# A change to a kernel

A Trainium2 kernel in Tile for eight cores. Each change is traced through the code before it is run; then its result is given, and at the end why.

## The inputs

From the reference program:

~~~python
kernel_name = 'mk_adj_preln_d2_adj_128_641b36'
def setup_float32(seed: int = 0):
    np.random.seed(seed)
    _w = jnp.asarray
    def _rec_inputs():
        import jax
        import jax.numpy as jnp
        _gk = jax.random.key(0)
        x = -0.003407 + 1.001 * jax.random.normal(jax.random.fold_in(_gk, 1), (3327, 128), jnp.float32)
        _a = jax.random.bernoulli(jax.random.fold_in(_gk, 2), 0.00961827, (3327, 3327))
        _a = jnp.logical_or(_a, jnp.swapaxes(_a, -1, -2))
        _a = jnp.logical_or(_a, jnp.eye(3327, dtype=bool))
        _af = _a.astype(jnp.float32)
        _af = _af * jax.random.uniform(jax.random.fold_in(_gk, 3), (3327, 3327), jnp.float32, 0.05, 1)
        adj = _af
        return x, adj
    x, adj = _rec_inputs()
    def _L0_gnn_setup():
        import jax, jax.numpy as jnp
        import numpy as np
        N = 1024
        IN_DIM = 128
        OUT_DIM = 128
        HEADS = 4
        def _gatv2_head(x, A_shape, w1, w2, a, Wlin):
            x1 = x @ w1
            x2 = x @ w2
            E = jax.nn.leaky_relu(x1[:, None, :] + x2[None, :, :], negative_slope=0.01)
            s = E @ a
            s = jnp.tanh(s / 8.0) * 8.0
            s = jnp.exp(s) * A_shape
            s = s / jnp.sum(s, axis=-1, keepdims=True)
            out = s @ x @ Wlin.T
            return jax.nn.leaky_relu(out, negative_slope=0.01)
        key = jax.random.key(0)
        ks = jax.random.split(key, 7)
        x = jax.random.normal(ks[0], (N, IN_DIM), dtype=jnp.float32)
        A_shape = jax.random.uniform(ks[1], (N, N), dtype=jnp.float32)
        w1 = jax.random.normal(ks[2], (HEADS, IN_DIM, OUT_DIM), dtype=jnp.float32)
        w2 = jax.random.normal(ks[3], (HEADS, IN_DIM, OUT_DIM), dtype=jnp.float32)
        a = jax.random.normal(ks[4], (HEADS, OUT_DIM), dtype=jnp.float32)
        Wlin = jax.random.normal(ks[5], (HEADS, OUT_DIM, IN_DIM), dtype=jnp.float32) * (1.0 / np.sqrt(IN_DIM))
        w = jax.random.normal(ks[6], (OUT_DIM * HEADS, OUT_DIM), dtype=jnp.float32)
        return {'x': x, 'A_shape': A_shape, 'w1': w1, 'w2': w2, 'a': a, 'Wlin': Wlin, 'w': w}
    _L0_gnn_all = _L0_gnn_setup()
    _L0_gnn_in = {k: v for k, v in _L0_gnn_all.items() if k in ('w1', 'w2', 'a', 'Wlin', 'w', )}
    del _L0_gnn_all
    def _L1_gnn_setup():
        import jax, jax.numpy as jnp
        import numpy as np
        N = 8192
        IN_DIM = 128
        OUT_DIM = 128
        EDGE_P = 0.002
        key = jax.random.key(0)
        k1, k2, k3, k4 = jax.random.split(key, 4)
        H = jax.random.normal(k1, (N, IN_DIM), dtype=jnp.float32)
        A = (jax.random.uniform(k2, (N, N)) < EDGE_P).astype(jnp.float32)
        limit = np.sqrt(6.0 / (IN_DIM + OUT_DIM)).astype(np.float32)
        W = jax.random.uniform(k3, (OUT_DIM, IN_DIM), minval=-limit, maxval=limit, dtype=jnp.float32)
        bound = 1.0 / np.sqrt(IN_DIM)
        b = jax.random.uniform(k4, (OUT_DIM,), minval=-bound, maxval=bound, dtype=jnp.float32)
        return {'H': H, 'A': A, 'W': W, 'b': b}
    _L1_gnn_all = _L1_gnn_setup()
    _L1_gnn_in = {k: v for k, v in _L1_gnn_all.items() if k in ('W', 'b', )}
    del _L1_gnn_all
    return {
        "x": x,
        "adj": adj,
        "L0_gnn_w1": _L0_gnn_in["w1"],
        "L0_gnn_w2": _L0_gnn_in["w2"],
        "L0_gnn_a": _L0_gnn_in["a"],
        "L0_gnn_Wlin": _L0_gnn_in["Wlin"],
        "L0_gnn_w": _L0_gnn_in["w"],
        "L1_gnn_W": _L1_gnn_in["W"],
        "L1_gnn_b": _L1_gnn_in["b"],
    }
def setup_inputs():
    return {k: jnp.asarray(v).astype(jnp.bfloat16) for k, v in setup_float32(0).items()}
~~~

## The kernel

This version passes the check below.

~~~python
import numpy as np
import ml_dtypes
import concourse.bass as bass
from concourse import mybir
dt = mybir.dt
OP = mybir.AluOpType
AF = mybir.ActivationFunctionType
E = mybir.EngineType
BF = dt.bfloat16
F32 = dt.float32
PSUM = bass.MemoryType.PSUM
N = 3327
D = 128
H = 4
C = 104
NB = 32
R = 416
RT = 4
NP = 13
EPS = 1e-5
ALPHA = 0.01
SEG = 13
NSEG = 8
CAP = 64
NF = 56
WX = H * D
HB = D + 2
ZE = 3 * D + 2
HW = RT * HB + RT * H
def input_shard_spec():
    return {}
def bc(ap, axis, n):
    ap = ap.unsqueeze(axis)
    shape = list(ap.shape)
    shape[axis] = n
    return ap.broadcast_to(shape)
def kernel(tc, ins, outs):
    nc = tc.nc
    x, adj = ins["x"], ins["adj"]
    out = outs[0]
    pid = nc.partition_id()
    start = nc.snap(pid * R - ((pid + 7) // 8), min_val=0, max_val=N - R)
    ident_d = nc.inline_tensor(np.eye(128).astype(ml_dtypes.bfloat16), name="ident_c")
    wt = np.zeros((C, 248), np.float32)
    for p in range(C):
        wt[p, 120 + p // SEG] = 2.0 ** (p % SEG)
    wt_d = nc.inline_tensor(wt.astype(ml_dtypes.bfloat16), name="wt_c")
    mkd = nc.dram_tensor("mkd", [2 * NP * NB, NSEG * 16], F32)
    x1d = nc.dram_tensor("x1d", [R, WX], BF)
    p1d = nc.dram_tensor("p1d", [R, NB * H], BF)
    lst = nc.dram_tensor("lst", [NP, 2, NB * 2 * CAP], BF)
    with tc.tile_pool(name="keep", bufs=1) as K:
        ident = K.tile([128, 128], BF, name="ident")
        AT = K.tile([C, RT, 8, R], BF, name="AT")
        HG = K.tile([128, 8, HW], BF, name="HG")
        hTo = K.tile([128, R], BF, name="hTo")
        xo = K.tile([C, RT, D], BF, name="xo")
        w1 = K.tile([128, H, D], BF, name="w1")
        w2 = K.tile([128, H, D], BF, name="w2")
        aT = K.tile([128, H], BF, name="aT")
        a2 = K.tile([128, H, 4, 4, 2, H], BF, name="a2")
        wlT = K.tile([128, H, D], BF, name="wlT")
        wo = K.tile([128, H, D], BF, name="wo")
        wgT = K.tile([128, D], BF, name="wgT")
        brow = K.tile([1, D], BF, name="brow")
        ones = K.tile([128, 128], BF, name="ones")
        onef = K.tile([128, 1], F32, name="onef")
        dinv = K.tile([C, RT], F32, name="dinv")
        nnz = K.tile([1, 1], F32, name="nnz")
        flag = K.tile([1, 1], dt.int32, name="flag")
        cnt = K.tile([128, 2 * 4], F32, name="cnt")
        prow = K.tile([128, 1], F32, name="prow")
        idk = K.tile([128, 128], F32, name="idk")
        numT = K.tile([128, H, R], BF, name="numT")
        identf = K.tile([128, 128], F32, name="identf")
        dinvB = K.tile([128, R], F32, name="dinvB")
        xn = K.tile([C, RT, D], F32, name="xn")
        zs = K.tile([128, RT * D + 2], BF, name="zs")
        za = K.tile([128, 8, ZE], BF, name="za")
        mh = K.tile([C, RT], F32, name="mh")
        Q = dict(ident=ident, ones=ones, xo=xo, wlT=wlT, wo=wo, wgT=wgT, brow=brow, dinv=dinv, numT=numT, xn=xn, zs=zs, mh=mh)
        with tc.tile_pool(name="xsp", bufs=1) as X, tc.tile_pool(name="lst", bufs=1) as Z:
            XS = [X.tile([128, RT, 8, WX], BF, name=f"xs{v}") for v in range(2)]
            OH0 = X.tile([128, NB, 2, CAP], BF, name="OH0")
            PL = [X.tile([128, 2, NB, H], BF, name=f"pl{v}") for v in range(2)]
            with tc.manual_schedule(engines={E.PE, E.Activation, E.DVE, E.Pool, E.SP}):
                ed = Edges(tc, Z, locals())
                with (tc.tile_pool(name="pro", bufs=1) as P,
                      tc.tile_pool(name="prop", bufs=2, space=PSUM) as PP):
                    prologue(tc, ins, start, P, PP, ed, locals())
                edge_scores(tc, ed, locals())
        fl = nc.values_load(flag[0:1, 0:1], min_val=0, max_val=1)
        with tc.If(fl != 0, label="dense"):
            dense_scores(tc, ident, AT, HG, hTo, w1, w2, aT, numT, Q)
            send_ahead(tc, za, zs)
        layer_tail(tc, out, ident, identf, AT, dinvB, xn, zs, za)
def zcol(t):
    return t * D + (ZE - 3 * D) * (t == RT - 1)
def row_tile(nc, P, psum, Q, t):
    i = slice(t * C, t * C + C)
    G = {}
    def tile(shape, d, name):
        return P.tile(shape, d, name="rt_" + name)
    def heads():
        G["po"] = psum([128, H, C], F32)
        for h in range(H):
            nc.tensor.matmul(G["po"][:, h, :], Q["wlT"][:, h, :], Q["numT"][:, h, i], start=True, stop=True)
    def leaky():
        zl = tile([128, H, C], F32, "zl")
        G["lh"] = tile([128, H, C], BF, "lh")
        nc.scalar.mul(zl[:], G["po"][:], ALPHA)
        nc.vector.tensor_tensor(G["lh"][:], G["po"][:], zl[:], OP.max)
    def concat():
        G["px"] = psum([C, D], F32)
        for h in range(H):
            nc.tensor.matmul(G["px"][:], G["lh"][:, h, :], Q["wo"][:, h, :], start=(h == 0), stop=(h == H - 1))
    def stats():
        xn = Q["xn"][:, t, :]
        st, mv = tile([C, 6], F32, "st"), tile([C, 2], F32, "mv")
        ve, rs, nm = [tile([C, 1], F32, n) for n in ("ve", "rs", "nm")]
        G.update(rs=rs, nm=nm)
        nc.vector.tensor_tensor(xn, G["px"][:], Q["xo"][:, t, :], OP.add)
        nc.vector.bn_stats(st[:], xn)
        nc.vector.bn_aggr(mv[:], st[:])
        nc.vector.tensor_scalar(ve[:], mv[:, 1:2], EPS, None, OP.add)
        nc.gpsimd.tensor_tensor(rs[:], ve[:], Q["mh"][:, 0:1], OP.pow)
        nc.vector.scalar_tensor_tensor(nm[:], mv[:, 0:1], -1.0, rs[:], OP.mult, OP.mult)
    def norm():
        G["h2"] = tile([C, D], BF, "h2")
        nc.scalar.activation(G["h2"][:], Q["xn"][:, t, :], AF.Relu, bias=G["nm"][:], scale=G["rs"][:])
    def turn():
        ps = psum([128, C], BF)
        G["h2T"] = tile([128, C], BF, "h2T")
        nc.tensor.transpose(ps[:], G["h2"][:], Q["ident"][0:C, 0:C])
        nc.vector.tensor_copy(G["h2T"][:], ps[:])
    def out():
        ph = psum([C, D], F32)
        nc.tensor.matmul(ph[:], G["h2T"][:], Q["wgT"][:], start=True, stop=False)
        nc.tensor.matmul(ph[:], Q["ones"][0:1, 0:C], Q["brow"][:], start=False, stop=True)
        nc.scalar.activation(Q["zs"][0:C, zcol(t):zcol(t) + D], ph[:], AF.Copy, scale=Q["dinv"][:, t:t + 1])
    return [(0.0, heads), (0.3, leaky), (2.2, concat), (2.4, stats), (4.6, norm), (6.2, turn), (7.6, out)]
def hrow(HG, b, n=D):
    t, r = b // 8, b % 8
    return HG[0:C, r, t * HB:t * HB + n]
def first(b):
    return (b % 8) * R + (b // 8) * C
def lin_in(nc, PL, p1d, ip):
    for w in range(2):
        a = ip * 32 + w * 16
        nc.sync.dma_start(out=PL[ip % 2][C:C + 16, w].rearrange("p b h -> p (b h)"), in_=p1d[a:a + 16, :])
def x_rows(nc, XS, x1d, ip, g):
    for w in range(2):
        a = ip * 32 + w * 16
        nc.sync.dma_start(out=XS[w][C:C + 16, g, :, :], in_=bc(x1d[a:a + 16, :], 1, 8))
def prologue(tc, ins, start, P, PP, ed, v):
    nc = tc.nc
    x, adj = ins["x"], ins["adj"]
    (ident, AT, HG, hTo, xo, w1, w2, aT, a2, wlT, wo, wgT, brow, ones, onef, dinv, nnz, prow, idk, XS, PL, cnt) = [
        v[k] for k in "ident AT HG hTo xo w1 w2 aT a2 wlT wo wgT brow ones onef dinv nnz prow idk XS PL cnt".split()]
    identf, dinvB, zs, mh = v["identf"], v["dinvB"], v["zs"], v["mh"]
    mkd, x1d, p1d, OH0 = v["mkd"], v["x1d"], v["p1d"], v["OH0"]
    An = P.tile([C, RT, NB * C], BF, name="An")
    idle = P.tile([128, 640], BF, name="idle")
    nc.vector.memset(idle[:], 0.0)
    nc.vector.memset(An[:, :, R:R + 1], 0.0)
    rows = adj[bass.ds(start, R), :].rearrange("(t p) c -> p t c", p=C)
    wt = P.tile([C, 248], BF, name="wt")
    an = P.tile([H, D], BF, name="an")
    wln = P.tile([128, H + 1, D], BF, name="wln")
    nc.sync.dma_start(out=xo[:], in_=x[bass.ds(start, R), :].rearrange("(t p) d -> p t d", p=C))
    nc.scalar.dma_start(out=ident[:], in_=v["ident_d"][:, :])
    nc.scalar.dma_start(out=an[:], in_=ins["L0_gnn_a"][:, :])
    nc.sync.dma_start(out=An[:, :, 0:R], in_=rows[:, :, 0:R])
    nc.scalar.dma_start(out=w2[:], in_=ins["L0_gnn_w2"][:, :, :].rearrange("h d f -> d h f"))
    nc.scalar.dma_start(out=wt[:], in_=v["wt_d"][:, :])
    nc.sync.dma_start(out=An[:, :, R + 1:2 * R], in_=rows[:, :, R:2 * R - 1])
    for q in range(1, 4):
        nc.sync.dma_start(out=An[:, :, 2 * R * q:2 * R * (q + 1)], in_=rows[:, :, 2 * R * q - 1:2 * R * (q + 1) - 1])
    nc.sync.dma_start(out=w1[:], in_=ins["L0_gnn_w1"][:, :, :].rearrange("h d f -> d h f"))
    nc.sync.dma_start(out=wln[:, 0:H, :], in_=ins["L0_gnn_Wlin"][:, :, :].rearrange("h o d -> o h d"))
    nc.sync.dma_start(out=wln[:, H, :], in_=ins["L1_gnn_W"][:, :])
    nc.sync.dma_start(out=wo[:], in_=ins["L0_gnn_w"][:, :].rearrange("(h o) f -> o h f", o=D))
    nc.sync.dma_start(out=brow[:], in_=ins["L1_gnn_b"][:].unsqueeze(0))
    pay = P.tile([128, RT, WX], BF, name="pay")
    pah = P.tile([128, HW], BF, name="pah")
    nc.gpsimd.memset(pah[:], 1.0)
    nc.gpsimd.memset(a2[:], 0.0)
    nc.gpsimd.memset(zs[96:, :], 0.0)
    nc.gpsimd.memset(zs[0:96, 3 * D:ZE], 0.0)
    nc.gpsimd.iota(prow[:], [[0, 1]], base=0, channel_multiplier=1, allow_small_or_imprecise_dtypes=True)
    nc.gpsimd.iota(idk[:], [[1, 128]], base=0, channel_multiplier=0, allow_small_or_imprecise_dtypes=True)
    nc.vector.memset(ones[:], 1.0)
    nc.vector.memset(onef[:], 1.0)
    nc.vector.memset(cnt[:], 0.0)
    nc.vector.memset(mh[:], -0.5)
    nc.vector.memset(pay[96:, :, :], 0.0)
    nc.vector.tensor_scalar(idk[:], idk[:], float(2 ** SEG), None, OP.mult)
    def spin(n):
        for k in range(n):
            pw = PP.tile([128, 512], F32, name="px2")
            nc.tensor.matmul(pw[:], idle[:, 0:128], idle[:, 128:], start=True, stop=True)
    spin(6)
    ps = PP.tile([128, H], BF, name="ptr", tag="pt", bufs=3)
    nc.tensor.transpose(ps[:], an[:], ident[0:H, 0:H])
    nc.scalar.copy(aT[:], ps[:])
    spin(2)
    wa = P.tile([128, 2, H], BF, name="wa")
    def linear(u, w):
        ps = PP.tile([128, H, D], BF, name="ptr", tag="pt", bufs=3)
        for h in range(H):
            nc.tensor.transpose(ps[:, h, :], w[:, h, :], ident[:])
        wT = P.tile([128, H, D], BF, name="wT", bufs=2)
        nc.scalar.copy(wT[:], ps[:])
        if u:
            spin(2)
        pa = PP.tile([128, H], F32, name="pq", bufs=1)
        for h in range(H):
            nc.tensor.matmul(pa[:, h:h + 1], wT[:, h, :], aT[:, h:h + 1], start=True, stop=True)
        nc.scalar.mul(wa[:, u, :], pa[:], ALPHA)
    linear(1, w2)
    spin(1)
    st = P.tile([C, RT, 6], F32, name="st")
    mv = P.tile([C, RT, 2], F32, name="mv")
    rs, ve, nm = [P.tile([C, RT], F32, name=n) for n in ("rs", "ve", "nm")]
    ho = P.tile([C, RT, D], BF, name="ho")
    for t in range(RT):
        nc.vector.bn_stats(st[:, t, :], xo[:, t, :])
    for t in range(RT):
        nc.vector.bn_aggr(mv[:, t, :], st[:, t, :])
    nc.vector.tensor_scalar(ve[:], mv[:, :, 1], EPS, None, OP.add)
    nc.gpsimd.tensor_tensor(rs[:], ve[:], mh[:], OP.pow)
    nc.vector.scalar_tensor_tensor(nm[:], mv[:, :, 0], -1.0, rs[:], OP.mult, OP.mult)
    for t in range(RT):
        nc.vector.tensor_scalar(ho[:, t, :], xo[:, t, :], rs[:, t:t + 1], nm[:, t:t + 1], OP.mult, OP.add)
    nc.vector.tensor_scalar(ho[:], ho[:], 0.0, None, OP.max)
    nc.gpsimd.tensor_copy(pah[0:C, 0:RT * HB].rearrange("p (t d) -> p t d", d=HB)[:, :, 0:D], ho[:])
    mks = P.tile([128, 2, R], F32, name="mks")
    nzc = P.tile([C, 16], F32, name="nzc")
    pm = {}
    mk_of = {}
    def cols(q):
        r, half = q // 2, q % 2
        ps = PP.tile([C, 2, R], BF, name="pat", tag="pt", bufs=3)
        for k in range(2):
            for t in range(RT):
                c = first(16 * half + 8 * k + r)
                nc.tensor.transpose(ps[:, k, t * C:(t + 1) * C], An[:, t, c:c + C], ident[0:C, 0:C])
        dst = AT[:, 2 * half:2 * half + 2, r, :]
        if q % 4 == 3:
            nc.vector.tensor_copy(dst, ps[:])
        else:
            nc.scalar.copy(dst, ps[:])
        mk = mk_of[q] = P.tile([C, 2, R], BF, name="mk", bufs=6)
        nc.vector.tensor_scalar(mk[:], dst, 0.0, 0.0, OP.not_equal, OP.add, accum_out=nzc[:, q:q + 1])
    def masks(q):
        r, half = q // 2, q % 2
        if r == 0:
            pm[half] = PP.tile([128, R], F32, name="pm")
        for k in range(2):
            b = 8 * k + r
            o = 120 - 8 * b
            nc.tensor.matmul(pm[half][:], wt[:, o:o + 128], mk_of[q][:, k, :], start=(r == 0 and k == 0), stop=(r == 7 and k == 1))
        if r == 7:
            nc.vector.tensor_copy(mks[:, half, :], pm[half][:])
            mask_out(half, 0, 8)
    def mask_out(half, g0, g1):
        dst = bass.AP(mkd[:, :].tensor, (g0 * NB + half * 16) * NSEG * 16, [[16, 128], [NB * NSEG * 16, g1 - g0], [1, 16]])
        nc.sync.dma_start(out=dst, in_=mks[:, half, 16 * g0:16 * g1].rearrange("p (g i) -> p g i", i=16))
    x1 = P.tile([C, RT, WX], BF, name="x1")
    p1 = P.tile([C, RT, NB, H], BF, name="p1")
    def rows_t():
        ps = PP.tile([128, R], BF, name="ptr", tag="pt", bufs=3)
        for t in range(RT):
            nc.tensor.transpose(ps[:, t * C:(t + 1) * C], ho[:, t, :], ident[0:C, 0:C])
        nc.scalar.copy(hTo[:], ps[:])
    def lin_rows(u):
        pq = PP.tile([C, RT, H], F32, name="pq", bufs=1)
        for t in range(RT):
            nc.tensor.matmul(pq[:, t, :], hTo[:, t * C:(t + 1) * C], wa[:, u, :], start=True, stop=True)
        if u:
            nc.vector.tensor_copy(pah[0:C, RT * HB:], pq[:].rearrange("p t h -> p (t h)"))
        else:
            for t in range(RT):
                nc.vector.tensor_copy(p1[:, t, :, :], bc(pq[:, t, :], 1, NB))
            nc.sync.dma_start(out=p1d[:, :].rearrange("(t p) f -> p t f", p=C), in_=p1[:].rearrange("p t b h -> p t (b h)"))
    def x2_rows(t):
        pw = PP.tile([C, 512], F32, name="px2")
        nc.tensor.matmul(pw[:], hTo[:, t * C:(t + 1) * C], w2[:].rearrange("d h f -> d (h f)"), start=True, stop=True)
        if t % 2:
            nc.vector.tensor_copy(pay[0:C, t, :], pw[:])
        else:
            nc.scalar.copy(pay[0:C, t, :], pw[:])
    def x1_rows(t):
        pw = PP.tile([C, 512], F32, name="px2")
        nc.tensor.matmul(pw[:], hTo[:, t * C:(t + 1) * C], w1[:].rearrange("d h f -> d (h f)"), start=True, stop=True)
        nc.scalar.copy(x1[:, t, :], pw[:])
        if t == RT - 1:
            nc.sync.dma_start(out=x1d[:, :].rearrange("(t p) f -> p t f", p=C), in_=x1[:])
    LAG = 4
    for q in range(16 + LAG):
        if q < 16:
            cols(q)
        if q >= LAG:
            masks(q - LAG)
        if q == 3:
            rows_t()
        if q == 4:
            lin_rows(1)
        if q in (4, 5, 6, 7):
            x2_rows(q - 4)
    mk0, mk1 = ed.load([0]), ed.load([1])
    hold = P.tile([1, 1], F32, name="hold")
    linear(0, w1)
    for t in range(RT):
        x1_rows(t)
    lin_rows(0)
    for half in range(2):
        mask_out(half, 8, 2 * NP)
    with tc.collective(replica_groups=[list(range(8))], shared_outs=[XS[0][:], HG[:]], sems=RT + 1) as cc:
        def send(k):
            if k < RT:
                cc.remote_dma_broadcast_einops(XS[0][:, k], pay[:, k, :], remote_sem=cc.sems[k], repeat="R p f -> S p R f")
            else:
                cc.remote_dma_broadcast_einops(HG[:], pah[:], remote_sem=cc.sems[k], repeat="R p f -> S p R f")
        send(0)
        send(RT)
        nc.gpsimd.tensor_copy(hold[:], mk0[0:1, 0, 0:1])
        for k in range(1, RT):
            send(k)
        cc.wait_inc(cc.sems[0], 16, acquire=[XS[0][:, 0]])
        cc.wait_inc(cc.sems[RT], 16, acquire=[HG[:]])
        for k in range(1, RT):
            cc.wait_inc(cc.sems[k], 16, acquire=[XS[0][:, k]])
    def group0(b0, b1):
        for lo, hi, k in ((0, C, 0), (C, 128, 1)):
            nc.sync.dma_start(out=OH0[lo:hi, b0:b1].rearrange("p b v s -> p (b v s)"),
                              in_=ed.lst[0, k, b0 * 2 * CAP:b1 * 2 * CAP].partition_broadcast(hi - lo))
    def x_copy(k):
        nc.sync.dma_start(out=XS[1][0:C, k, :, :], in_=XS[0][0:C, k, :, :])
        x_rows(nc, XS, x1d, 0, k)
    x_copy(0)
    lin_in(nc, PL, p1d, 0)
    x_copy(1)
    for h in range(H):
        for k in range(4):
            nc.gpsimd.tensor_copy(a2[:, h, k, k, :, h], aT[:, h:h + 1].broadcast_to([128, 2]))
    ops, more = ed.compact("a", [0], mk0), ed.compact("b", [1], mk1)
    for k in range(len(ops) - 1):
        ops[k][1]()
        if 8 <= k:
            more.pop(0)[1]()
    nc.vector.tensor_copy(identf[:], ident[:])
    group0(0, 8)
    group0(8, 16)
    x_copy(2)
    group0(16, 24)
    x_copy(3)
    group0(24, 32)
    pdr = PP.tile([1, R], F32, name="pq", bufs=1)
    for b in range(NB):
        nc.tensor.matmul(pdr[:], ones[0:C, 0:1], AT[:, b // 8, b % 8, :], start=(b == 0), stop=(b == NB - 1))
    dgr = P.tile([1, R], F32, name="dgr")
    nc.scalar.copy(dgr[:], pdr[:])
    ps = PP.tile([128, (H + 1) * D], BF, name="ptr", tag="pt", bufs=3)
    for k in range(H + 1):
        nc.tensor.transpose(ps[:, k * D:(k + 1) * D], wln[:, k, :], ident[:])
    nc.scalar.copy(wlT[:].rearrange("p h d -> p (h d)"), ps[:, 0:H * D])
    nc.scalar.copy(wgT[:], ps[:, H * D:])
    pdeg = PP.tile([C, RT], F32, name="pm")
    for t in range(RT):
        nc.tensor.matmul(pdeg[:, t:t + 1], dgr[:, t * C:(t + 1) * C], onef[0:1], start=True, stop=True)
    nz1 = P.tile([C, 1], F32, name="nz1")
    nc.vector.reduce_sum(nz1[:], nzc[:], axis=mybir.AxisListType.X)
    pnz = PP.tile([1, 1], F32, name="pm")
    nc.tensor.matmul(pnz[:], nz1[:], onef[0:C], start=True, stop=True)
    nc.vector.tensor_copy(nnz[:], pnz[:])
    for u in range(2):
        for w in range(2):
            nc.vector.tensor_copy(PL[u][0:C, w].rearrange("p (t r) h -> p t r h", r=8),
                                  HG[0:C, :, RT * HB:].rearrange("p r (t h) -> p t r h", h=H))
    dg, pos, dp = [P.tile([C, RT], F32, name=n) for n in ("dg", "pos", "dp")]
    nc.vector.tensor_scalar(dg[:], pdeg[:], 1.0, None, OP.add)
    nc.vector.tensor_scalar(pos[:], dg[:], 0.0, None, OP.is_gt)
    nc.vector.tensor_tensor(dg[:], dg[:], pos[:], OP.mult)
    nc.vector.tensor_scalar(dp[:], pos[:], -1.0, 1.0, OP.mult, OP.add)
    nc.vector.tensor_tensor(dg[:], dg[:], dp[:], OP.add)
    nc.gpsimd.tensor_tensor(dp[:], dg[:], mh[:], OP.pow)
    nc.vector.tensor_tensor(dinv[:], dp[:], pos[:], OP.mult)
    ops[-1][1]()
    for _, op in more:
        op()
    d4 = P.tile([C, RT, 128], F32, name="d4")
    for t in range(RT):
        nc.vector.tensor_copy(d4[:, t, :], dinv[:, t:t + 1].broadcast_to([C, 128]))
    pdb = PP.tile([128, R], F32, name="pm")
    for t in range(RT):
        nc.tensor.matmul(pdb[:, t * C:(t + 1) * C], d4[:, t, :], identf[0:C, 0:C], start=True, stop=True)
    nc.scalar.copy(dinvB[:], pdb[:])
    for k in range(9):
        pw = PP.tile([128, 512], F32, name="px2")
        nc.tensor.matmul(pw[:], ed.ls[:, 0].rearrange("p v s -> p (v s)"), idle[:, 128:], start=True, stop=True)
class Edges:
    def __init__(self, tc, P, v):
        self.nc, self.P = tc.nc, P
        self.mkd, self.lst, self.idk, self.cnt = [v[k] for k in "mkd lst idk cnt".split()]
    @staticmethod
    def room(tl):
        return 2 if tl == [1] else len(tl)
    def load(self, tl):
        nc = self.nc
        n = self.room(tl)
        mk = self.P.tile([128, n, 128], F32, name="cmk%d" % n, bufs=2 if n == 1 else 1)
        for u, t in enumerate(tl):
            n = min(2, NP - 2 * t) * 64
            if n < 128:
                nc.vector.memset(mk[n:, u, :], 0.0)
            for q in range(n // 64):
                nc.sync.dma_start(out=mk[q * 64:q * 64 + 64, u, :],
                                  in_=self.mkd[128 * t + 64 * q:128 * t + 64 * q + 64, :].rearrange("(w b) m -> b w m", w=2))
        return mk[:, 0:len(tl)]
    def compact(self, key, tl, mk):
        nc, P = self.nc, self.P
        n = len(tl)
        i32 = dt.int32
        ops = []
        def TT(*a):
            ops.append((1, lambda: nc.vector.tensor_tensor(*a)))
        def TS(*a, **k):
            ops.append((1, lambda: nc.vector.tensor_scalar(*a, **k)))
        def STT(*a):
            ops.append((1, lambda: nc.vector.scalar_tensor_tensor(*a)))
        def CP(*a):
            ops.append((1, lambda: nc.vector.tensor_copy(*a)))
        def MAX(*a):
            ops.append((3, lambda: nc.vector.max(*a)))
        def REP(*a):
            ops.append((3, lambda: nc.vector.match_replace(*a)))
        def T(s, shape, d=F32):
            m = self.room(tl)
            return P.tile([128, m] + shape, d, name=s + key + str(m))[:, 0:n]
        F, CF, K2, d16, mf, p2, rem = [T(s, [NF]) for s in "F CF K2 d16 mf p2 rem".split()]
        ki, eb = T("ki", [NF], i32), T("eb", [NF], i32)
        Y, X2, FC = T("Y", [6, 16]), T("X2", [16]), T("FC", [CAP])
        ky = T("ky", [128])
        STT(ky[:], mk[:], 0.0, bc(self.idk[:], 1, n), OP.is_gt, OP.mult)
        TT(ky[:], ky[:], mk[:], OP.add)
        for r in range(NF // 8):
            for u in range(n):
                MAX(F[:, u, 8 * r:8 * r + 8], ky[:, u, :])
            if r + 1 < NF // 8:
                for u in range(n):
                    REP(ky[:, u, :], F[:, u, 8 * r:8 * r + 8], ky[:, u, :], 0.0)
        def split(key, ki, mf, d16):
            CP(ki, key)
            TS(ki, ki, 2 ** SEG - 1, None, OP.bitwise_and)
            CP(mf, ki)
            TT(d16, key, mf, OP.subtract)
            TS(d16, d16, 16.0 / 2 ** SEG, -126.0, OP.mult, OP.add)
        def top(mf, d16, eb, p2, code):
            TS(p2.bitcast(i32), mf.bitcast(i32), 0x7F800000, None, OP.bitwise_and)
            TS(eb, mf.bitcast(i32), 23, None, OP.logical_shift_right)
            TT(code, d16, eb, OP.add)
            STT(code, mf, 0.0, code, OP.is_gt, OP.mult)
        split(F[:], ki[:], mf[:], d16[:])
        top(mf[:], d16[:], eb[:], p2[:], CF[:])
        TT(rem[:], mf[:], p2[:], OP.subtract)
        TT(K2[:], F[:], p2[:], OP.subtract)
        STT(K2[:], rem[:], 0.0, K2[:], OP.is_gt, OP.mult)
        for u in range(n):
            MAX(X2[:, u, 0:8], K2[:, u, :])
        for u in range(n):
            REP(K2[:, u, :], X2[:, u, 0:8], K2[:, u, :], 0.0)
        for u in range(n):
            MAX(X2[:, u, 8:16], K2[:, u, :])
        mx, dx = T("mx", [2, 16]), T("dx", [16])
        px, ex = T("px", [16]), T("ex", [2, 16], i32)
        kx = T("kx", [16], i32)
        split(X2[:], kx[:], mx[:, :, 0, :], dx[:])
        for lv in range(5):
            m = mx[:, :, lv % 2, :]
            TS(px[:].bitcast(i32), m.bitcast(i32), 0x7F800000, None, OP.bitwise_and)
            TS(ex[:, :, lv % 2, :], m.bitcast(i32), 23, None, OP.logical_shift_right)
            if lv < 4:
                TT(mx[:, :, (lv + 1) % 2, :], m, px[:], OP.subtract)
            TT(Y[:, :, 1 + lv, :], dx[:], ex[:, :, lv % 2, :], OP.add)
            STT(Y[:, :, 1 + lv, :], m, 0.0, Y[:, :, 1 + lv, :], OP.is_gt, OP.mult)
        CP(FC[:, :, 0:40], CF[:, :, 0:40])
        CP(Y[:, :, 0, :], CF[:, :, 40:56])
        for r in range(3):
            for u in range(n):
                MAX(FC[:, u, 40 + 8 * r:48 + 8 * r], Y[:, u].rearrange("p a b -> p (a b)"))
            if r < 2:
                for u in range(n):
                    yv = Y[:, u].rearrange("p a b -> p (a b)")
                    REP(yv, FC[:, u, 40 + 8 * r:48 + 8 * r], yv, 0.0)
        ci, lo, sg = [T(s, [CAP], i32) for s in "ci lo sg".split()]
        ls, vd = T("ls", [2, CAP], BF), T("vd", [CAP], BF)
        self.ls = ls
        TS(ci[:], FC[:], 1.0, None, OP.subtract)
        TS(lo[:], ci[:], 15, None, OP.bitwise_and)
        TS(sg[:], ci[:], 8, None, OP.logical_shift_right)
        TS(ci[:], ci[:], 4, 15, OP.logical_shift_right, OP.bitwise_and)
        STT(ls[:, :, 0, :], sg[:], float(SEG), lo[:], OP.mult, OP.add)
        TS(ls[:, :, 1, :], ci[:], float(C), None, OP.add)
        def store():
            for u, t in enumerate(tl):
                for q in range(min(2, NP - 2 * t)):
                    nc.sync.dma_start(out=self.lst[2 * t + q].rearrange("v (p s) -> p v s", s=CAP),
                                      in_=ls[q * 64:q * 64 + 64, u, :, :])
        ops.append((1, store))
        for u, t in enumerate(tl):
            ops.append((1, lambda u=u, t=t: nc.vector.tensor_scalar(vd[:, u, :], FC[:, u, :], 0.5, 0.0, OP.is_gt, OP.add,
                                                                    accum_out=self.cnt[:, t:t + 1])))
        return ops
DVE_RELU = (7, 15)
def edge_scores(tc, ed, v):
    nc = tc.nc
    (AT, HG, a2, XS, PL, x1d, p1d, ident, prow, cnt, onef, nnz, flag, numT) = [
        v[k] for k in "AT HG a2 XS PL x1d p1d ident prow cnt onef nnz flag numT".split()]
    with (tc.tile_pool(name="em", bufs=1, reuse_waits="tile") as P,
          tc.tile_pool(name="ez", bufs=2, space=PSUM) as PZ,
          tc.tile_pool(name="eo", bufs=1, space=PSUM) as PO):
        ev = []
        def at(t, fn):
            ev.append((t, len(ev), fn))
        G = [dict() for _ in range(NP)]
        U = 16
        OHS = [v["OH0"], P.tile([128, NB, 2, CAP], BF, name="OH1")]
        OJS = [P.tile([128, NB, 128], BF, name=f"OJ{k}") for k in range(2)]
        def flat(ip):
            return OHS[ip % 2][:].rearrange("p b v s -> p (b v s)")
        def lists(ip):
            nc.sync.dma_start(out=flat(ip)[0:C], in_=ed.lst[ip, 0].partition_broadcast(C))
            nc.sync.dma_start(out=flat(ip)[C:], in_=ed.lst[ip, 1].partition_broadcast(128 - C))
        def onehot(ip):
            nc.vector.tensor_scalar(flat(ip), flat(ip), prow[:], None, OP.is_equal)
        def turned(ip):
            nc.sync.dma_start_transpose(out=OJS[ip % 2][:], in_=flat(ip))
        def rowis(ip):
            OI = G[ip]["OI"] = P.tile([128, 16, NB], BF, name="OI", bufs=2)
            nc.gpsimd.tensor_copy(OI[:], OJS[ip % 2][:, :, C:C + 16].rearrange("e b i -> e i b"))
        def linrows(ip):
            lin_in(nc, PL, p1d, ip)
        def xrows(ip, g):
            x_rows(nc, XS, x1d, ip, g)
        def z(ip, u):
            g, h = u // H, u % H
            OH = OHS[ip % 2]
            pz = G[ip]["z", u] = PZ.tile([128, 8, 2, CAP], F32, name="pz")
            for k in range(8):
                for w in range(2):
                    nc.tensor.matmul(pz[:, k, w, :], XS[w][0:C + 16, g, k, h * D:(h + 1) * D], OH[0:C + 16, 8 * g + k, w, :],
                                     start=True, stop=True)
        def relu(ip, u):
            Rt = G[ip]["R", u] = P.tile([128, 8, 128], BF, name="Rt", bufs=5)
            src = G[ip]["z", u][:].rearrange("p k v s -> p k (v s)")
            if u in DVE_RELU and ip > 1 and (ip, u) != (NP - 1, U - 1):
                nc.vector.tensor_scalar(Rt[:], src, 1.0 - ALPHA, 0.0, OP.mult, OP.max)
            else:
                nc.scalar.activation(Rt[:], src, AF.Relu, scale=1.0 - ALPHA)
        def lin(ip, g):
            if g == 0:
                G[ip]["psc"] = PO.tile([128, NB, 2, H], F32, name="psc")
            for k in range(8):
                b = 8 * g + k
                nc.tensor.matmul(G[ip]["psc"][:, b, :, :], OHS[ip % 2][0:C + 16, b].rearrange("p v s -> p (v s)"),
                                 PL[ip % 2][0:C + 16, :, b, :], start=(b == 0), stop=False)
        def score(ip, u):
            g, h = u // H, u % H
            for k in range(8):
                b = 8 * g + k
                nc.tensor.matmul(G[ip]["psc"][:, b - b % 4:b - b % 4 + 4, :, :], G[ip]["R", u][:, k, :], a2[:, h, b % 4, :, :, :],
                                 start=False, stop=(b == NB - 1 and h == H - 1))
        def weights(ip):
            th = P.tile([128, H, NB], F32, name="th", bufs=2)
            se = G[ip]["se"] = P.tile([128, H, NB], BF, name="se", bufs=2)
            for w in range(2):
                e = slice(64 * w, 64 * w + 64)
                nc.scalar.activation(th[e], G[ip]["psc"][e, :, w, :].rearrange("e b h -> e h b"), AF.Tanh, scale=0.125)
            nc.scalar.activation(se[:], th[:], AF.Exp, scale=8.0)
        def spread(ip, b0=0, b1=NB):
            if b0 == 0:
                G[ip]["T"] = P.tile([128, H, 16, NB], BF, name="T", bufs=2)
            nc.vector.tensor_tensor(G[ip]["T"][:, :, :, b0:b1], bc(G[ip]["OI"][:, :, b0:b1], 1, H),
                                    bc(G[ip]["se"][:, :, b0:b1], 2, 16), OP.mult)
        def scat(ip, g, wide=False):
            Tf = G[ip]["T"][:].rearrange("e h i b -> e (h i) b")
            if wide:
                pz = PZ.tile([128, 2, 8, H * 16], F32, name="pz")
                ps = [pz[:, w] for w in range(2)]
            else:
                ps = [PO.tile([128, 8, H * 16], F32, name=f"ps{w}") for w in range(2)]
            G[ip]["pst", g] = ps
            for k in range(8):
                for w in range(2):
                    e = slice(64 * w, 64 * w + 64)
                    nc.tensor.matmul(ps[w][:, k, :], OJS[ip % 2][e, 8 * g + k, :], Tf[e, :, 8 * g + k], start=True, stop=True)
        def adjm(ip, g, w):
            if w == 0:
                G[ip]["ST", g] = P.tile([C, 8, 2, H, 16], BF, name="ST", bufs=3)
            a = ip * 32 + w * 16
            nc.vector.tensor_tensor(G[ip]["ST", g][:, :, w], G[ip]["pst", g][w][0:C].rearrange("j k (h i) -> j k h i", h=H),
                                    bc(AT[:, g, :, a:a + 16], 2, H), OP.mult)
        def num(ip, g, k0):
            if g == 0 and k0 == 0:
                G[ip]["pn"] = PO.tile([128, D + 1], F32, name="pn")
            for k in range(k0, k0 + 4):
                b = 8 * g + k
                nc.tensor.matmul(G[ip]["pn"][:], G[ip]["ST", g][:, k].rearrange("j v h i -> j (v h i)"), hrow(HG, b, D + 1),
                                 start=(b == 0), stop=(b == NB - 1))
        def quot(ip):
            pn = G[ip]["pn"]
            rc = P.tile([128, 1], F32, name="rc", bufs=2)
            nN = G[ip]["nN"] = P.tile([128, D], BF, name="nN", bufs=2)
            nc.vector.reciprocal(rc[:], pn[:, D:D + 1])
            nc.vector.tensor_scalar(nN[:], pn[:, 0:D], rc[:], None, OP.mult)
        def turn(ip):
            ps = PO.tile([128, 2, H, 16], BF, name="psc" if ip == NP - 2 else "ps0")
            nc.tensor.transpose(ps[:].rearrange("p v h i -> p (v h i)"), G[ip]["nN"][:], ident[:])
            for w in range(2):
                a = ip * 32 + w * 16
                nc.vector.tensor_copy(numT[:, :, a:a + 16], ps[:, w])
        for ip in range(NP):
            o = U * ip
            for u in range(U):
                at(o + u, lambda ip=ip, u=u: z(ip, u))
                at(o + u + 0.5, lambda ip=ip, u=u: relu(ip, u))
                at(o + u + (2.6 if u else 3.4), lambda ip=ip, u=u: score(ip, u))
            for g in range(4):
                at(o + 4 * g + (2.2 if g else 3.2), lambda ip=ip, g=g: lin(ip, g))
            if ip + 1 < NP:
                at(o + 3.7, lambda ip=ip: lists(ip + 1))
                at(o + 3.8, lambda ip=ip: linrows(ip + 1))
                at(o + 9.5, lambda ip=ip: onehot(ip + 1))
                for g in range(4):
                    at(o + 4 * g + 4.3, lambda ip=ip, g=g: xrows(ip + 1, g))
            at(o + 4.6, lambda ip=ip: turned(ip))
            at(o + 10.2, lambda ip=ip: rowis(ip))
            n = o + U
            if ip == NP - 1:
                at(n + 2.7, lambda ip=ip: weights(ip))
                for k in range(2):
                    at(n + 2.8 + 0.05 * k, lambda ip=ip, b=16 * k: spread(ip, b, b + 16))
                for g, t in enumerate((n + 2.9, n + 2.95, n + 3.7, n + 4.5)):
                    at(t, lambda ip=ip, g=g: scat(ip, g, g in (1, 2)))
                    for w in range(2):
                        at(t + 0.2, lambda ip=ip, g=g, w=w: adjm(ip, g, w))
                        at(t + 3.0 + w, lambda ip=ip, g=g, w=w: num(ip, g, 4 * w))
                at(n + 9.0, lambda ip=ip: quot(ip))
                at(n + 10.0, lambda ip=ip: turn(ip))
                continue
            dt_ = 3.1 if ip == NP - 2 else 4.0
            at(n + 1.9, lambda ip=ip: weights(ip))
            at(n + 3.5, lambda ip=ip: spread(ip))
            for g in range(4):
                t = n + 5.1 + dt_ * g
                at(t, lambda ip=ip, g=g: scat(ip, g))
                for w in range(2):
                    at(t + 0.2, lambda ip=ip, g=g, w=w: adjm(ip, g, w))
                    at(t + 2.3 + w, lambda ip=ip, g=g, w=w: num(ip, g, 4 * w))
            at(n + 8.6 + 3.1 * dt_ + (2.0 if ip == NP - 2 else 0.0), lambda ip=ip: quot(ip))
            at(n + 9.8 + 3.1 * dt_ + (2.0 if ip == NP - 2 else 0.0), lambda ip=ip: turn(ip))
        for t in range(RT):
            t0 = U * (3 * t + 4) + 22.4
            for dt_, fn in row_tile(nc, P, lambda shape, d: PO.tile(shape, d, name="ps1"), v["Q"], t):
                at(t0 + dt_, fn)
        def pieces(key, tl, t0, t1):
            q, due = [], [0, 0]
            def start():
                q.extend(ed.compact(key, tl, ed.load(tl)))
                due[1] = sum(w for w, _ in q)
            def step(f):
                while q and due[0] <= f * due[1]:
                    w, op = q.pop(0)
                    due[0] += w
                    op()
            at(t0, start)
            for k in range(150):
                at(t0 + 3 + (t1 - t0 - 3) * k / 150, lambda k=k: step(k / 150))
            at(t1, lambda: step(2))
        pieces("b", [2, 3], 0.5, 50.0)
        pieces("b", [4, 5], 51.0, 112.0)
        pieces("a", [6], 113.0, 150.0)
        def check():
            vs = P.tile([128, 1], F32, name="vs")
            nc.vector.reduce_sum(vs[:], cnt[:], axis=mybir.AxisListType.X)
            pf = PO.tile([1, 1], F32, name="ps0")
            nc.tensor.matmul(pf[:], vs[:], onef[:], start=True, stop=True)
            fd = P.tile([1, 1], F32, name="fd")
            nc.vector.tensor_tensor(fd[:], nnz[:], pf[:], OP.not_equal)
            nc.vector.tensor_copy(v["zs"][0:1, 3 * D:3 * D + 1], fd[:])
        def ahead():
            za = v["za"]
            send_ahead(tc, za, v["zs"])
            fa = P.tile([1, 1], F32, name="fa")
            nc.vector.reduce_max(fa[:], za[0:1, :, 3 * D], axis=mybir.AxisListType.X)
            nc.vector.tensor_copy(flag[:], fa[:])
        at(U * 11 + 15.5, ahead)
        at(160.0, check)
        at(U * NP - 2.0, lambda: tc.mark_branch_hint_location("dense", "LikelyTaken", engines=[E.PE]))
        at(U * NP + 23.0, lambda: tc.mark_branch_hint_location("dense", "LikelyTaken", engines=[E.DVE]))
        def begin():
            for b in range(0, NB, 8):
                oh = OHS[0][:, b:b + 8].rearrange("p b v s -> p (b v s)")
                nc.vector.tensor_scalar(oh, oh, prow[:], None, OP.is_equal)
        at(-1.0, begin)
        for _, _, fn in sorted(ev, key=lambda e: e[:2]):
            fn()
def send_ahead(tc, za, zs):
    with tc.collective(replica_groups=[list(range(8))], shared_outs=[za[:]], sems=1) as cc:
        (recv,) = cc.sems
        cc.remote_dma_broadcast_einops(za[:], zs[:, 0:ZE], remote_sem=recv, repeat="R p f -> S p R f")
        cc.wait_inc(recv, 16, acquire=[za[:]])
def dense_scores(tc, ident, AT, HG, hTo, w1, w2, aT, numT, Q):
    nc = tc.nc
    ATf = AT[:].rearrange("p t r i -> p (t r) i")
    with tc.tile_pool(name="fb", bufs=1) as P, tc.tile_pool(name="fbp", bufs=2, space=PSUM) as PP:
        x2T = P.tile([128, H, RT, 8, C], BF, name="x2T")
        x1T = P.tile([128, H, R], F32, name="x1T")
        hT = P.tile([128, RT, 8, C], BF, name="hT")
        zero = P.tile([C, 128], BF, name="zerof")
        nc.vector.memset(zero[:], 0.0)
        with tc.For_i(0, 8, 1) as r:
            for t in range(RT):
                pt = PP.tile([128, C], BF, name="pft")
                hs = P.tile([C, D], BF, name="hsf")
                nc.vector.tensor_copy(hs[:], HG[0:C, bass.ds(r, 1), t * HB:t * HB + D].rearrange("p a d -> p (a d)"))
                nc.tensor.transpose(pt[:], hs[:], ident[0:C, 0:C])
                nc.vector.tensor_copy(hT[:, t, bass.ds(r, 1), :].rearrange("p a c -> p (a c)"), pt[:])
        for h in range(H):
            ps = PP.tile([128, 512], F32, name="pfx")
            nc.tensor.matmul(ps[:, 0:R], w1[:, h, :], hTo[:], start=True, stop=True)
            nc.vector.tensor_copy(x1T[:, h, :], ps[:, 0:R])
            with tc.For_i(0, 8, 1) as r:
                ps = PP.tile([128, RT, C], F32, name="pfx")
                hs = P.tile([128, RT, C], BF, name="hsx")
                nc.vector.tensor_copy(hs[:], hT[:, :, bass.ds(r, 1), :].rearrange("p t a c -> p t (a c)"))
                nc.tensor.matmul(ps[:], w2[:, h, :], hs[:], start=True, stop=True)
                nc.vector.tensor_copy(x2T[:, h, :, bass.ds(r, 1), :].rearrange("p t a c -> p t (a c)"), ps[:])
        with tc.For_i(0, NP, 1) as ip:
            ST = P.tile([C, NB, 128], BF, name="STf")
            with tc.For_i(0, 32, 1) as r:
                th = P.tile([C, H, NB], F32, name="thf")
                for h in range(H):
                    b1 = P.tile([128, 1], F32, name="b1f")
                    nc.vector.tensor_copy(b1[:], x1T[:, h, bass.ds(ip * 32 + r, 1)])
                    z = P.tile([128, NB * C], BF, name="zf", bufs=2)
                    nc.scalar.activation(z[:], x2T[:, h].rearrange("p t r c -> p (t r c)"), AF.Identity, bias=b1[:])
                    nc.vector.scalar_tensor_tensor(z[:], z[:], ALPHA, z[:], OP.mult, OP.max)
                    with tc.For_i(0, 8, 1) as q:
                        sc = PP.tile([C, 4], F32, name="pfs")
                        zq = P.tile([128, 4 * C], BF, name="zqf")
                        nc.vector.tensor_copy(zq[:], z[:, bass.ds(q * (4 * C), 4 * C)])
                        for b in range(4):
                            nc.tensor.matmul(sc[:, b:b + 1], zq[:, b * C:(b + 1) * C], aT[:, h:h + 1], start=True, stop=True)
                        nc.scalar.activation(th[:, h, bass.ds(q * 4, 4)], sc[:], AF.Tanh, scale=0.125)
                nc.scalar.activation(th[:], th[:], AF.Exp, scale=8.0)
                col = nc.snap((r // 16) * 64 + r % 16)
                for h in range(H):
                    nc.vector.tensor_tensor(ST[:, :, bass.ds(col + 16 * h, 1)],
                                            th[:, h, :].unsqueeze(2), ATf[:, :, bass.ds(ip * 32 + r, 1)], OP.mult)
            acc = P.tile([128, D + 1], F32, name="accf")
            nc.vector.memset(acc[:], 0.0)
            with tc.For_i(0, 8, 1) as r:
                pn = PP.tile([128, D + 1], F32, name="pfx")
                hs = P.tile([C, HW], BF, name="hsn")
                nc.vector.tensor_copy(hs[:], HG[0:C, bass.ds(r, 1), :].rearrange("p a d -> p (a d)"))
                for t in range(RT):
                    ss = P.tile([C, 128], BF, name="ssf")
                    nc.vector.tensor_copy(ss[:], ST[:, bass.ds(r + 8 * t, 1), :].rearrange("p a d -> p (a d)"))
                    nc.tensor.matmul(pn[:], ss[:], hs[:, t * HB:t * HB + D + 1], start=(t == 0), stop=(t == RT - 1))
                nc.vector.tensor_tensor(acc[:], acc[:], pn[:], OP.add)
            rc = P.tile([128, 1], F32, name="rcf")
            nc.vector.reciprocal(rc[:], acc[:, D:D + 1])
            nN = P.tile([128, D], BF, name="nNf")
            nc.vector.tensor_scalar(nN[:], acc[:, 0:D], rc[:], None, OP.mult)
            pt = PP.tile([128, 2, H, 16], BF, name="pft")
            nc.tensor.transpose(pt[:].rearrange("p v h i -> p (v h i)"), nN[:], ident[:])
            for w in range(2):
                for h in range(H):
                    nc.vector.tensor_copy(numT[:, h, bass.ds(ip * 32 + w * 16, 16)], pt[:, w, h, :])
        for t in range(RT):
            for _, fn in row_tile(nc, P, lambda shape, d: PP.tile(shape, d, name="pft"), Q, t):
                fn()
def layer_tail(tc, out, ident, identf, AT, dinvB, xn, zs, za):
    nc = tc.nc
    with tc.tile_pool(name="tail", bufs=1) as P, tc.tile_pool(name="tailp", bufs=1, space=PSUM) as PP:
        zl = P.tile([128, 8, D], BF, name="zl")
        yo = P.tile([128, RT * D], BF, name="yo")
        ya = P.tile([128, 8, RT * D], BF, name="ya")
        nc.gpsimd.memset(yo[96:, :], 0.0)
        py = PP.tile([128, R], F32, name="py")
        px = PP.tile([128, R], F32, name="px")
        with tc.collective(replica_groups=[list(range(8))], shared_outs=[zl[:]], sems=1) as cc:
            (recv,) = cc.sems
            cc.remote_dma_broadcast_einops(zl[:], zs[:, ZE:], remote_sem=recv, repeat="R p f -> S p R f")
            cc.wait_inc(recv, 16, acquire=[zl[:]])
        for b in range(24):
            nc.tensor.matmul(py[:], za[0:C, b % 8, (b // 8) * D:(b // 8 + 1) * D], AT[:, b // 8, b % 8, :], start=(b == 0), stop=False)
        for t in range(RT):
            nc.tensor.matmul(py[:, t * C:(t + 1) * C], zs[0:C, zcol(t):zcol(t) + D], ident[0:C, 0:C], start=False, stop=False)
        for t in range(RT):
            nc.tensor.transpose(px[:, t * C:(t + 1) * C], xn[:, t, :], identf[0:C, 0:C])
        for b in range(24, NB):
            nc.tensor.matmul(py[:], zl[0:C, b % 8, :], AT[:, b // 8, b % 8, :], start=False, stop=(b == NB - 1))
        y = P.tile([128, R], F32, name="y")
        yT = P.tile([128, R], BF, name="yT")
        nc.vector.tensor_tensor(y[:], py[:], dinvB[:], OP.mult)
        nc.vector.scalar_tensor_tensor(yT[:], y[:], 0.0, px[:], OP.max, OP.add)
        yv = yT[:].rearrange("d (p t) -> d t p", t=RT)
        po = PP.tile([C, RT, D], BF, name="po")
        for t in range(RT):
            nc.tensor.transpose(po[:, t, :], yv[:, t, :], ident[:])
        nc.vector.tensor_copy(yo[0:C, 0:2 * D], po[:, 0:2, :].rearrange("p t d -> p (t d)"))
        nc.scalar.copy(yo[0:C, 2 * D:], po[:, 2:4, :].rearrange("p t d -> p (t d)"))
        with tc.collective(replica_groups=[list(range(8))], shared_outs=[ya[:]], sems=1) as cc:
            (recv,) = cc.sems
            cc.remote_dma_broadcast_einops(ya[:], yo[:], remote_sem=recv, repeat="R p f -> S p R f")
            cc.wait_inc(recv, 16, acquire=[ya[:]])
        nc.sync.dma_start(out=out[R - 1:N, :].rearrange("(r p t) d -> p r (t d)", p=C, t=RT), in_=ya[0:C, 1:, :])
        nc.scalar.dma_start(out=out[0:R - RT, :].rearrange("(p t) d -> p (t d)", t=RT), in_=ya[0:C - 1, 0, :])
        nc.scalar.dma_start(out=out[R - RT:R - 1, :].rearrange("(p t) d -> p (t d)", p=1), in_=ya[C - 1:C, 0, 0:(RT - 1) * D])
~~~

## The check

Each version is built for the chip and then run in the instruction-level simulator with its race detector on. The run must end, and the outputs must be finite and agree with the reference within bounds. A version can fail by a data race, a semaphore race, a deadlock, NaN or inf, wrong values, a read of memory that it has not written, or a refusal by the build. The simulator fills memory that was never written with NaN and refuses most reads of bytes that still belong to an earlier tile. Tile gives a tile its slot at its first write; tiles of one tag take their slots in the order in which the code first writes them, while other ready work may be reordered; a deadlock over slots is found when the kernel is built.

## Change 1, to the kernel above

~~~diff
--- before.py
+++ after.py
@@ -324,7 +324,7 @@
                 cc.remote_dma_broadcast_einops(HG[:], pah[:], remote_sem=cc.sems[k], repeat="R p f -> S p R f")
         send(0)
         send(RT)
-        nc.gpsimd.tensor_copy(hold[:], mk0[0:1, 0, 0:1])
+        nc.gpsimd.tensor_copy(hold[:], mk1[64:65, 0, 0:1])
         for k in range(1, RT):
             send(k)
         cc.wait_inc(cc.sems[0], 16, acquire=[XS[0][:, 0]])
@@ -345,17 +345,6 @@
         for k in range(4):
             nc.gpsimd.tensor_copy(a2[:, h, k, k, :, h], aT[:, h:h + 1].broadcast_to([128, 2]))
     ops, more = ed.compact("a", [0], mk0), ed.compact("b", [1], mk1)
-    for k in range(len(ops) - 1):
-        ops[k][1]()
-        if 8 <= k:
-            more.pop(0)[1]()
-    nc.vector.tensor_copy(identf[:], ident[:])
-    group0(0, 8)
-    group0(8, 16)
-    x_copy(2)
-    group0(16, 24)
-    x_copy(3)
-    group0(24, 32)
     pdr = PP.tile([1, R], F32, name="pq", bufs=1)
     for b in range(NB):
         nc.tensor.matmul(pdr[:], ones[0:C, 0:1], AT[:, b // 8, b % 8, :], start=(b == 0), stop=(b == NB - 1))
@@ -370,35 +359,53 @@
     for t in range(RT):
         nc.tensor.matmul(pdeg[:, t:t + 1], dgr[:, t * C:(t + 1) * C], onef[0:1], start=True, stop=True)
     nz1 = P.tile([C, 1], F32, name="nz1")
-    nc.vector.reduce_sum(nz1[:], nzc[:], axis=mybir.AxisListType.X)
-    pnz = PP.tile([1, 1], F32, name="pm")
-    nc.tensor.matmul(pnz[:], nz1[:], onef[0:C], start=True, stop=True)
-    nc.vector.tensor_copy(nnz[:], pnz[:])
-    for u in range(2):
-        for w in range(2):
-            nc.vector.tensor_copy(PL[u][0:C, w].rearrange("p (t r) h -> p t r h", r=8),
-                                  HG[0:C, :, RT * HB:].rearrange("p r (t h) -> p t r h", h=H))
     dg, pos, dp = [P.tile([C, RT], F32, name=n) for n in ("dg", "pos", "dp")]
-    nc.vector.tensor_scalar(dg[:], pdeg[:], 1.0, None, OP.add)
-    nc.vector.tensor_scalar(pos[:], dg[:], 0.0, None, OP.is_gt)
-    nc.vector.tensor_tensor(dg[:], dg[:], pos[:], OP.mult)
-    nc.vector.tensor_scalar(dp[:], pos[:], -1.0, 1.0, OP.mult, OP.add)
-    nc.vector.tensor_tensor(dg[:], dg[:], dp[:], OP.add)
-    nc.gpsimd.tensor_tensor(dp[:], dg[:], mh[:], OP.pow)
-    nc.vector.tensor_tensor(dinv[:], dp[:], pos[:], OP.mult)
+    d4 = P.tile([C, RT, 128], F32, name="d4")
+    T = {}
+    def count():
+        T["pnz"] = PP.tile([1, 1], F32, name="pm")
+        nc.tensor.matmul(T["pnz"][:], nz1[:], onef[0:C], start=True, stop=True)
+    def lin_cols(u, w):
+        nc.vector.tensor_copy(PL[u][0:C, w].rearrange("p (t r) h -> p t r h", r=8),
+                              HG[0:C, :, RT * HB:].rearrange("p r (t h) -> p t r h", h=H))
+    def wide():
+        pdb = PP.tile([128, R], F32, name="pm")
+        for t in range(RT):
+            nc.tensor.matmul(pdb[:, t * C:(t + 1) * C], d4[:, t, :], identf[0:C, 0:C], start=True, stop=True)
+        nc.scalar.copy(dinvB[:], pdb[:])
+    side = [lambda: nc.vector.reduce_sum(nz1[:], nzc[:], axis=mybir.AxisListType.X), count,
+            lambda: nc.vector.tensor_scalar(dg[:], pdeg[:], 1.0, None, OP.add),
+            lambda: nc.vector.tensor_scalar(pos[:], dg[:], 0.0, None, OP.is_gt),
+            lambda: nc.vector.tensor_tensor(dg[:], dg[:], pos[:], OP.mult),
+            lambda: nc.vector.tensor_scalar(dp[:], pos[:], -1.0, 1.0, OP.mult, OP.add),
+            lambda: nc.vector.tensor_tensor(dg[:], dg[:], dp[:], OP.add),
+            lambda: nc.gpsimd.tensor_tensor(dp[:], dg[:], mh[:], OP.pow),
+            lambda: nc.vector.tensor_copy(nnz[:], T["pnz"][:]),
+            lambda: nc.vector.tensor_copy(identf[:], ident[:])]
+    side += [lambda u=u, w=w: lin_cols(u, w) for u in range(2) for w in range(2)]
+    side += [lambda: nc.vector.tensor_tensor(dinv[:], dp[:], pos[:], OP.mult)]
+    side += [lambda t=t: nc.vector.tensor_copy(d4[:, t, :], dinv[:, t:t + 1].broadcast_to([C, 128])) for t in range(RT)]
+    side += [wide]
+    for k in range(len(ops) - 1):
+        ops[k][1]()
+        if k < 40 and k % 2 == 1:
+            more.pop(0)[1]()
+        elif k >= 40 and k % 2 == 1 and side:
+            side.pop(0)()
+    for fn in side:
+        fn()
+    group0(0, 8)
+    group0(8, 16)
+    x_copy(2)
+    group0(16, 24)
+    x_copy(3)
+    group0(24, 32)
+    for k in range(9):
+        pw = PP.tile([128, 512], F32, name="px2")
+        nc.tensor.matmul(pw[:], ed.ls[:, 0].rearrange("p v s -> p (v s)"), idle[:, 128:], start=True, stop=True)
     ops[-1][1]()
     for _, op in more:
         op()
-    d4 = P.tile([C, RT, 128], F32, name="d4")
-    for t in range(RT):
-        nc.vector.tensor_copy(d4[:, t, :], dinv[:, t:t + 1].broadcast_to([C, 128]))
-    pdb = PP.tile([128, R], F32, name="pm")
-    for t in range(RT):
-        nc.tensor.matmul(pdb[:, t * C:(t + 1) * C], d4[:, t, :], identf[0:C, 0:C], start=True, stop=True)
-    nc.scalar.copy(dinvB[:], pdb[:])
-    for k in range(9):
-        pw = PP.tile([128, 512], F32, name="px2")
-        nc.tensor.matmul(pw[:], ed.ls[:, 0].rearrange("p v s -> p (v s)"), idle[:, 128:], start=True, stop=True)
 class Edges:
     def __init__(self, tc, P, v):
         self.nc, self.P = tc.nc, P
~~~

### Trace

1. Hunks in order.
 (a) The `hold` copy on Pool reads `mk1[64:65, 0, 0:1]` instead of `mk0[0:1, 0, 0:1]`. It touches SBUF tile `cmk2` and `hold`.
 (b) The loop that ran `ops` with `more`, the `identf` copy, `group0` and the late `x_copy` calls leave their place ahead of `pdr`.
 (c) The `nz1`/`pnz`, `PL`, `dg`/`pos`/`dp`/`dinv`, `d4` and `pdb` work becomes closures in `side`. This touches PSUM tag `pm` and SBUF tiles `nz1`, `nnz`, `PL`, `dinv`, `d4`, `identf`, `dinvB`.
 (d) A new loop runs `ops[0..len-2]`, pops `more` at odd `k < 40`, and pops `side` at odd `k >= 40`. The rest of `side`, then `group0` and `x_copy`, follow.
 (e) Nine `px2` matmuls on `ed.ls` now stand before `ops[-1][1]()` and before the rest of `more`. Formerly they stood after both.

2. Hunk (a): is partition 64 of `mk1` written before the read? `load([1])` has `n = min(2, 13 - 2) * 64 = 128`, so no memset runs. The loop `for q in range(n // 64)` issues two DMAs, to rows 0..63 and 64..127 of `mk[:, 0, :]`. Row 64 comes from the second, with `mkd` rows 192..255.
 Those rows are groups 6 and 7 (32 rows per group). `mask_out(half, 0, 8)` wrote groups 0..7 for both halves before the loads were issued. The bytes have a writer.

3. Could the Pool wait of (a) close a cycle? The load of `mk1` is on SP, behind the mask stores, which depend on PE and DVE work from the `q` loop. None of these needs a send that comes after `hold`. No cycle. The operand goes from partition 64 to partition 0 on Pool, one element of F32. The Trainium skill does not say that input and output partitions must agree there, and SBUF is a memory that Pool reaches. Nothing printed turns this into a failure, though it stays a small uncertainty.

4. Hunk (d) needs the length of `ops`, for `n = 1`. Building the keys takes STT and TT, 2. Seven MAX and six REP bring it to 15. `split` has CP, TS, CP, TT, TS: 20. `top` has four: 24. TT, TT, STT: 27. MAX, REP, MAX: 30. The second `split`: 35. The levels give 4 × 5 + 4 = 24: 59. Two CP: 61. Three MAX and two REP: 66. Four TS on `ci`, `lo`, `sg`, `ci`: 70. STT and TS into `ls`: 72. `store`: 73. The count op: 74.
 So indices 70 and 71 write `ls`, index 72 is `store`, and index 73 is the `cnt` op. The loop runs `k = 0..72` and includes the store of list `a`, so `group0` after it reads rows of `lst` that have been written.

5. Pops by hand. `more` is popped at k = 1, 3, ..., 39, which is 20 pops, so `more` indices 0..19 run. The last one run is the closing TS of the first `split`. `side` is popped at k = 41, 43, ..., 71, which is 16 pops.
 `side` has 10 + 4 + 1 + 4 + 1 = 20 entries, and the remaining four run in `for fn in side`. They are three `d4` copies and `wide`. All `d4` slices are written before `wide` reads them.

6. Is the order inside `side` sound? `count` (entry 1) comes after the `nz1` reduction (entry 0). `T["pnz"]` is set before entry 8 reads it. `identf` at entry 9 precedes `wide`. `dinv` at entry 14 comes after `pow` at entry 7, which is a Pool result that Tile orders for DVE. `mh` was set in the prologue. The closures over `u`, `w` and `t` bind defaults. Closed.

7. Tag `pm` with the pool's two buffers: `pm[0]`, `pm[1]`, `pdeg`, `pnz`, `pdb` are first written in that order. `pdeg` takes the slot of `pm[0]`, whose reader is the `mks` copy. `pnz` takes that of `pm[1]`. `pdb` takes that of `pdeg`, whose reader, the first `dg` op, is issued before `wide`. No slot wait points forward.
 Tag `pq` has one buffer: `pdr` follows `lin_rows(0)`, which is read by the `p1` copies. Closed.

8. Do `pdr`, `dgr`, `pdeg` and the weight transposes have their inputs now that they precede the list work? `AT` was filled by `cols`, `wln` by its DMAs, `nzc` by the masks. `PL` rows 0..C-1 read `HG`, after the collective's wait. All written earlier.

9. Hunk (e): which tile is `ed.ls`? `compact` sets `self.ls = ls` when it is called, at list construction. The line `ops, more = ed.compact("a", [0], mk0), ed.compact("b", [1], mk1)` calls `b` last, so `ed.ls` is the tile `lsb2` of list `b`, not `lsa1`.
 Formerly the matmuls stood after `for _, op in more: op()`, so both writes of `lsb2` preceded the read.

10. Where is `lsb2` now written? Only by the `more` ops at indices 70 and 71 (`n = 1` again, so the same count). By step 5 only indices 0..19 have run when `nc.tensor.matmul(pw[:], ed.ls[:, 0].rearrange("p v s -> p (v s)"), idle[:, 128:], ...)` is issued. Index 20 onward runs in the final `for _, op in more`, after all nine matmuls.
 Could an earlier tile of that name have filled the bytes? `compact` with key `b` is called for the first time here; `pieces("b", [2, 3], ...)` comes later in `edge_scores`. So no write to `lsb2` precedes the read.

11. Could a reordering move the write ahead of the read? The block is under `tc.manual_schedule` for PE and DVE. Beyond that, the write is traced after the read, so the dependency is write-after-read and keeps the matmul first. The read takes bytes of a tile that has not even had its first write, and hence no slot of its own.
 The product goes to `pw`, which nobody reads, so output values are not the point. The read itself is the violation, and uninitialised bytes are NaN in any case.

12. Weighing: steps 2 to 8 leave nothing that fails. Step 10 is certain on every schedule: PE reads `lsb2` as stationary operand with no prior writer. The forecast is a read of never-written memory. The other possible forms are a build refusal for a tile read before its first write, or a NaN report in `pw`.

Verdict before the run: it reads memory that it has not written, or goes out of bounds (chance of passing: 3 in 100).

### Result

The version read memory that it had not written, or went out of bounds.

~~~text
concourse.bass_interp.WorkerFailure: Worker process crashed during simulation: 1 (exit code 1), 2 (exit code 1), 3 (exit code 1), 4 (exit code 1), 5 (exit code 1), 6 (exit code 1), 7 (exit code 1), 8 (exit code 1)
Worker 1 raised RuntimeError: Attempt to read data for sbuf tensor lsb2_680 (id: 122) accessed memory that's uninitialized
(The other workers' errors are in this exception's `raised`, and on stderr.)
~~~

## Trying a fix

Steps 9 and 10 found this fault: `lsb2_680` is the `lsb2` tile behind `ed.ls`. The repair must give the nine matmuls a written stationary operand. Keeping list `a`'s `ls` preserves their place before the rest of `more`, which moving them would undo.

~~~diff
--- before.py
+++ after.py
@@ -345,5 +345,7 @@
         for k in range(4):
             nc.gpsimd.tensor_copy(a2[:, h, k, k, :, h], aT[:, h:h + 1].broadcast_to([128, 2]))
-    ops, more = ed.compact("a", [0], mk0), ed.compact("b", [1], mk1)
+    ops = ed.compact("a", [0], mk0)
+    lsa = ed.ls
+    more = ed.compact("b", [1], mk1)
     pdr = PP.tile([1, R], F32, name="pq", bufs=1)
     for b in range(NB):
@@ -403,5 +405,5 @@
     for k in range(9):
         pw = PP.tile([128, 512], F32, name="px2")
-        nc.tensor.matmul(pw[:], ed.ls[:, 0].rearrange("p v s -> p (v s)"), idle[:, 128:], start=True, stop=True)
+        nc.tensor.matmul(pw[:], lsa[:, 0].rearrange("p v s -> p (v s)"), idle[:, 128:], start=True, stop=True)
     ops[-1][1]()
     for _, op in more:
~~~

Indices 70 and 71 of `ops` write both halves of `lsa1` on all 128 partitions, and the loop reaches index 72 before the matmuls. The shape stays 128 by 128 in BF16 and no tile is added. The later `pieces("a", [6], ...)` reuses the slot only after these reads. What remains is a fault hidden by the crash, such as the cross-partition `hold` copy or the moved `side` work; the code gives little ground for either. Chance of passing: 92 in 100.

The patched version passed the check.

The run confirms that list `a`'s `ls` is a written operand for the nine matmuls; the patched version was not run on a chip. The patch cures the fault and gives up no part of the change: the matmuls now wait for list `a`'s last `ls` writes. Moving them behind `for _, op in more` would also mend it. The `hold` copy and the moved `side` work passed only together with the rest, so neither is proven alone.

## Why change 1 failed

The deciding rule, that a plain matmul's read of never-written memory is refused, comes from the check and the result. Before the change, `for _, op in more` stood ahead of the matmuls, so every op of the second list had been issued when `ed.ls` was read. By the code only the checker objects: each result goes to a `pw` that nobody reads, and later matmul groups there open with `start=True`. A chip was not run.

The trace in hindsight. Steps 9 and 10 decided it: the binding of `ed.ls` to the second list's tile, then the count of 20 popped ops against writes at 70 and 71. Recounted, the 74 ops, the 16 `side` pops and the four left over all hold.

Step 8 is loose in "`nzc` by the masks": `masks(q)` does not write it; `cols(q)` does, through `accum_out=nzc[:, q:q + 1]`. The conclusion stands.

The result settles the doubt of step 12: the build did not refuse, and the simulator met the read. Step 3's Pool copy from partition 64 to 0 stays in the patched version, so the simulator accepts it; on a chip it is not run.

To carry over. When a change moves code that reads an attribute set at list-building time, such as `ed.ls`, find which call set it last, and count whether that list's writing ops have been issued before the read.
